# A change to a kernel

A Trainium2 kernel in Tile for eight cores. Each change is traced through the code before it is run; then its result is given, and at the end why.

## The inputs

From the reference program:

~~~python
kernel_name = 'mk_seq_postln_d2_jaxref_r8_a54be9'
~~~

The reference program's inputs, by name, type and shape, before any split over the cores:

~~~text
L0_attn_x: bfloat16 [2, 512, 512]
L0_attn_wq: bfloat16 [512, 4096]
L0_attn_wk: bfloat16 [512, 1024]
L0_attn_wv: bfloat16 [512, 1024]
L0_attn_wo: bfloat16 [4096, 512]
L0_ffn_W_gate: bfloat16 [1376, 512]
L0_ffn_W_up: bfloat16 [1376, 512]
L0_ffn_W_down: bfloat16 [512, 1376]
L1_attn_Wq: bfloat16 [512, 512]
L1_attn_Wk: bfloat16 [512, 128]
L1_attn_Wv: bfloat16 [512, 128]
L1_attn_Wo: bfloat16 [512, 512]
L1_ffn_weight: bfloat16 [512, 512]
L1_ffn_lora_A: bfloat16 [8, 512, 16]
L1_ffn_lora_B: bfloat16 [8, 16, 512]
L1_ffn_gw1: bfloat16 [32, 512]
L1_ffn_gb1: bfloat16 [32]
L1_ffn_ln_gamma: bfloat16 [32]
L1_ffn_ln_beta: bfloat16 [32]
L1_ffn_gw2: bfloat16 [8, 32]
L1_ffn_gb2: bfloat16 [8]
~~~

## The kernel

This version passes the check below.

~~~python
import math
import ml_dtypes
import numpy as np
import concourse.bass as bass
from concourse import mybir
from concourse.kernels.custom_comms.mesh import (
    tile_mesh_allgather_device,
    tile_mesh_alltoall_device,
)
A = mybir.AluOpType
AF = mybir.ActivationFunctionType
AX = mybir.AxisListType
BF = mybir.dt.bfloat16
F32 = mybir.dt.float32
F16 = mybir.dt.float16
RG = [list(range(8))]
ALL8 = ("core_a", "core_b", "hbm")
NEG = -1.0e30
EPS = 1e-5
def input_shard_spec():
    return {
        "L0_attn_wq": (None, ALL8),
        "L0_attn_wk": (None, ALL8),
        "L0_attn_wv": (None, ALL8),
        "L0_ffn_W_gate": ("core_a", ("core_b", "hbm")),
        "L0_ffn_W_up": ("core_a", ("core_b", "hbm")),
        "L0_ffn_W_down": (("core_b", "hbm"), "core_a"),
        "L1_ffn_weight": (ALL8, None),
    }
def _bits(a, half):
    a = a.astype(np.float32)
    return a.astype(np.float16).view(ml_dtypes.bfloat16) if half else a.astype(ml_dtypes.bfloat16)
def _consts():
    parts, off, n = [], {}, 0
    def add(name, a, half=True):
        nonlocal n
        off[name] = (n, n + a.shape[1], half)
        parts.append(_bits(a, half))
        n += a.shape[1]
    p = np.arange(128)
    add("ident", np.eye(128), False)
    add("ident16", np.eye(128))
    r0 = np.zeros((128, 128))
    for d in range(64):
        r0[d + 64, d] = -1.0
        r0[d, d + 64] = 1.0
    add("rot0", r0)
    r1 = np.zeros((128, 128))
    for j in range(4):
        for d in range(8):
            r1[32 * j + d + 8, 32 * j + d] = -1.0
            r1[32 * j + d, 32 * j + d + 8] = 1.0
    add("rot1", r1)
    q, k = p[:, None], p[None, :]
    prev = np.where(k > q, 0.0, NEG)
    own = np.where(k <= q, 0.0, NEG)
    add("mask", np.concatenate([prev, own], 1), False)
    pos = np.arange(512)[None, :]
    inv = 10000.0 ** (-(np.arange(128) % 64) / 64.0)
    add("cos0", np.cos(pos * inv[:, None]))
    add("sin0", np.sin(pos * inv[:, None]))
    kneg = np.zeros((128, 128))
    kneg[0, 16::32] = -1.0
    add("kneg", kneg)
    pick = np.zeros((128, 128))
    for j in range(4):
        pick[32 * j:32 * j + 16] = np.tile(np.repeat(np.eye(16), 4, 1), (1, 2))
    add("pick", pick, False)
    add("experts", np.tile(np.repeat(np.arange(8), 16)[None, :], (128, 1)))
    return np.concatenate(parts, 1), off
def _rank_consts():
    out, off = [], {}
    for r in range(8):
        parts, n = [], 0
        def add(name, a, half=True):
            nonlocal n
            off[name] = (n, n + a.shape[1], half)
            parts.append(_bits(a, half))
            n += a.shape[1]
        pos = np.tile(8 * np.arange(64) + r, 2)
        inv = 1.0 / 500000.0 ** (np.arange(0, 16, 2) / 16.0)
        cos = np.zeros((128, 128))
        sin = np.zeros((128, 128))
        for j in range(4):
            for d in range(16):
                cos[32 * j + d] = np.cos(pos * inv[d % 8])
                sin[32 * j + d] = np.sin(pos * inv[d % 8])
            cos[32 * j + 16] = 1.0
        add("cos1", np.repeat(cos, 4, 1))
        add("sin1", np.repeat(sin, 4, 1))
        add("cosk", cos)
        add("sink", sin)
        kk = (8 * np.arange(16)[None, :] + np.arange(8)[:, None]).reshape(-1)
        qq = 8 * np.arange(16) + r
        mask = np.zeros((128, 128))
        for j in range(4):
            mask[32 * j:32 * j + 16] = np.where(kk[None, :] <= qq[:, None], 0.0, NEG)
        add("mask", mask, False)
        out.append(np.concatenate(parts, 1))
    return np.stack(out), off
def kernel(tc, ins, outs):
    nc = tc.nc
    V, S, G, T = nc.vector, nc.scalar, nc.gpsimd, nc.tensor
    out = outs[0]
    cdata, co = _consts()
    rdata, ro = _rank_consts()
    cdram = nc.inline_tensor(cdata, name="kconst")
    rdram = nc.inline_tensor(rdata, name="krank")
    pool_cm = tc.sbuf_pool(name="main", bufs=1)
    work_cm = tc.sbuf_pool(name="work", bufs=2)
    with pool_cm as pool, work_cm as work:
        l0_cm = tc.sbuf_pool(name="l0", bufs=1)
        l0 = l0_cm.__enter__()
        ones = pool.tile([128, 128], BF, name="ones")
        ones4 = pool.tile([128, 512], BF, name="ones4")
        ones16 = pool.tile([1, 128], F16, name="ones16")
        G.memset(ones16[:], 1.0)
        V.memset(ones[:], 1.0)
        V.memset(ones4[:], 1.0)
        pid = nc.sync.partition_id()
        x_sb = l0.tile([128, 8, 512], BF, name="x_sb")
        xv = ins["L0_attn_x"][:, :, :].rearrange("b (n p) d -> p (b n) d", p=128)
        consts = pool.tile([128, cdata.shape[1]], BF, name="consts")
        nid = co["ident16"][1]
        wk = l0.tile([128, 4, 128], BF, name="wk")
        wv = l0.tile([128, 4, 128], BF, name="wv")
        wq = l0.tile([128, 4, 512], BF, name="wq")
        nc.scalar.dma_start(out=consts[:, 0:nid], in_=cdram[:, 0:nid])
        nc.sync.dma_start(out=x_sb[:, 0:2], in_=xv[:, 0:2])
        nc.sync.dma_start(out=x_sb[:, 2:4], in_=xv[:, 2:4])
        nc.sync.dma_start(out=x_sb[:, 4:6], in_=xv[:, 4:6])
        nc.scalar.dma_start(out=wk[:], in_=ins["L0_attn_wk"][:, :].rearrange("(c p) n -> p c n", p=128))
        nc.scalar.dma_start(out=wq[:], in_=ins["L0_attn_wq"][:, :].rearrange("(c p) n -> p c n", p=128))
        nc.sync.dma_start(out=consts[:, nid:], in_=cdram[:, nid:])
        nc.sync.dma_start(out=x_sb[:, 6:8], in_=xv[:, 6:8])
        nc.sync.dma_start(out=wv[:], in_=ins["L0_attn_wv"][:, :].rearrange("(c p) n -> p c n", p=128))
        def C(name):
            a, b, half = co[name]
            return consts[:, a:b].bitcast(F16) if half else consts[:, a:b]
        ident = C("ident")
        ident16 = C("ident16")
        wg = l0.tile([128, 2, 6, 128], BF, name="wg")
        wd = l0.tile([128, 6, 128], BF, name="wd")
        w1 = l0.tile([64, 512], BF, name="w1")
        G.memset(wd[:, 5], 0.0)
        for m, nm in enumerate(("L0_ffn_W_gate", "L0_ffn_W_up")):
            src = ins[nm]
            nc.sync.dma_start(out=wg[:, m, 0:5], in_=src[0:640, :].rearrange("(k p) d -> p k d", p=128))
            nc.sync.dma_start(out=wg[0:48, m, 5], in_=src[640:688, :])
        nc.sync.dma_start(out=wd[:, 0:5], in_=ins["L0_ffn_W_down"][:, 0:640].rearrange("p (k f) -> p k f", k=5))
        nc.sync.dma_start(out=wd[:, 5, 80:128], in_=ins["L0_ffn_W_down"][:, 640:688])
        nc.sync.dma_start(out=w1[:], in_=ins["L1_ffn_weight"][:, :])
        x_own = pool.tile([128, 512], BF, name="x_own")
        nc.sync.dma_start(
            out=x_own[:],
            in_=ins["L0_attn_x"][:, :, :].rearrange("b (i r) d -> r (b i) d", r=8)[bass.ds(pid, 1)].rearrange("r p d -> (r p) d"),
        )
        wo = pool.tile([128, 32, 512], BF, name="wo")
        wov = ins["L0_attn_wo"][:, :].rearrange("(r h p) n -> p h r n", h=4, p=128)
        wo_rh = wo[:].rearrange("p (r h) n -> p h r n", h=4)
        for h in range(4):
            nc.sync.dma_start(out=wo_rh[:, h], in_=wov[:, h])
        rconst = pool.tile([128, rdata.shape[2]], BF, name="rconst")
        wq1r = pool.tile([128, 4, 512], BF, name="wq1r")
        wk1r = pool.tile([128, 4, 128], BF, name="wk1r")
        wv1 = pool.tile([128, 4, 128], BF, name="wv1")
        wo1 = pool.tile([128, 4, 512], BF, name="wo1")
        lA = pool.tile([128, 4, 8, 16], BF, name="lA")
        lB = pool.tile([128, 512], BF, name="lB")
        gw1 = pool.tile([32, 512], BF, name="gw1")
        gw2 = pool.tile([8, 32], BF, name="gw2")
        gvec = pool.tile([32, 2], BF, name="gvec")
        gvecf = pool.tile([32, 2], F32, name="gvecf")
        brow = pool.tile([1, 40], BF, name="brow")
        def RC(name):
            a, b, half = ro[name]
            return rconst[:, a:b].bitcast(F16) if half else rconst[:, a:b]
        def late_loads(after):
            first = nc.sync.dma_start(out=wq1r[:], in_=ins["L1_attn_Wq"][:, :].rearrange("(c p) n -> p c n", p=128))
            tc.add_manual_dep(
                first.ins, after.ins.name,
                mybir.DependencyInfo(mybir.DependencyClass.Sync, mybir.DependencyReason.DATA))
            with tc.issue_after(first.ins):
                nc.sync.dma_start(out=wk1r[:], in_=ins["L1_attn_Wk"][:, :].rearrange("(c p) n -> p c n", p=128))
                nc.sync.dma_start(out=wv1[:], in_=ins["L1_attn_Wv"][:, :].rearrange("(c p) n -> p c n", p=128))
                nc.sync.dma_start(out=rconst[:], in_=rdram[bass.ds(pid, 1), :, :].rearrange("r p n -> (r p) n"))
                wo1v = ins["L1_attn_Wo"][:, :].rearrange("(g j h d) n -> j h d g n", j=2, h=4, d=16)
                for j in range(2):
                    for h in range(4):
                        nc.sync.dma_start(out=wo1[32 * h + 16 * j:32 * h + 16 * j + 16], in_=wo1v[j, h])
                for c in range(4):
                    nc.sync.dma_start(out=lA[:, c], in_=ins["L1_ffn_lora_A"][:, 128 * c:128 * c + 128, :].rearrange("e p r -> p e r"))
                nc.sync.dma_start(out=lB[:], in_=ins["L1_ffn_lora_B"][:, :, :].rearrange("e r n -> (e r) n"))
                nc.sync.dma_start(out=gw1[:], in_=ins["L1_ffn_gw1"][:, :])
                nc.sync.dma_start(out=gw2[:], in_=ins["L1_ffn_gw2"][:, :])
                nc.sync.dma_start(out=gvec[:, 0:1], in_=ins["L1_ffn_ln_gamma"][:].unsqueeze(1))
                nc.sync.dma_start(out=gvec[:, 1:2], in_=ins["L1_ffn_ln_beta"][:].unsqueeze(1))
                nc.sync.dma_start(out=brow[:, 0:32], in_=ins["L1_ffn_gb1"][:].unsqueeze(0))
                nc.sync.dma_start(out=brow[:, 32:40], in_=ins["L1_ffn_gb2"][:].unsqueeze(0))
        mhalf = pool.tile([128, 1], F32, name="mhalf")
        G.memset(mhalf[:], -0.5)
        mhalf2 = pool.tile([128, 1], F32, name="mhalf2")
        wq1 = pool.tile([128, 4, 2, 4, 4, 32], BF, name="wq1")
        wk1 = pool.tile([128, 4, 2, 4, 32], BF, name="wk1")
        G.memset(wq1[:].rearrange("p a b c d e -> p (a b c d e)"), 0.0)
        G.memset(wk1[:].rearrange("p a b c d -> p (a b c d)"), 0.0)
        mpad = pool.tile([128, 2, 4, 128], F16, name="mpad")
        G.memset(mpad[:].rearrange("p a b c -> p (a b c)"), 0.0)
        ksend = pool.tile([128, 2, 128], F16, name="ksend")
        vsend = pool.tile([128, 8, 17], F16, name="vsend")
        G.memset(vsend[:, :, 16], 1.0)
        def mm(o, l, r, start, stop, **kw):
            return T.matmul(o, l, r, start=start, stop=stop, **kw)
        def keep_warm(dst, k, after):
            with tc.issue_after(after.ins):
                for _ in range(k):
                    mm(dst, ones[:], ones4[:], True, True, skip_group_check=True)
        def halves(t):
            return [t[:, 0:256], t[:, 256:512]]
        def layernorm(ys, outs, split=False):
            st = work.tile([128, 2, 6], F32, tag="ln_st2")
            mv = work.tile([128, 2], F32, tag="ln_mv")
            ve = work.tile([128, 1], F32, tag="ln_ve")
            rs = work.tile([128, 1], F32, tag="ln_rs")
            for hf in range(2):
                V.bn_stats(st[:, hf], ys[hf])
            V.bn_aggr(mv[:], st[:])
            V.tensor_scalar(ve[:], mv[:, 1:2], EPS, None, A.add)
            last = G.tensor_tensor(rs[:], ve[:], mhalf[:], A.pow)
            if split:
                nb = work.tile([128, 1], F32, tag="ln_nb")
                V.scalar_tensor_tensor(nb[:], mv[:, 0:1], -1.0, rs[:], A.mult, A.mult)
                S.activation(outs[0], ys[0], AF.Identity, bias=nb[:], scale=rs[:])
            else:
                V.tensor_scalar(outs[0], ys[0], mv[:, 0:1], rs[:], A.subtract, A.mult)
            V.tensor_scalar(outs[1], ys[1], mv[:, 0:1], rs[:], A.subtract, A.mult)
            return last
        def transpose_x(xn, banks, xT):
            for hf in range(2):
                ps = banks[hf].rearrange("p (c t) -> p c t", c=2)
                for c in range(2):
                    T.transpose(ps[:, c], xn[hf][:, 128 * c:128 * c + 128], ident16)
                (S.copy, V.tensor_copy)[hf](xT[:, 2 * hf:2 * hf + 2], ps)
        def mm2(ys, l, r, start, stop):
            for hf in range(2):
                last = mm(ys[hf], l, r[:, 256 * hf:256 * hf + 256], start, stop)
            return last
        def emit_out(xn):
            ov = out[:, :, :].rearrange("b (i r) d -> (b i) r d", r=8)
            for hf in range(2):
                cols = slice(256 * hf, 256 * hf + 256)
                res = l1.tile([128, 8, 256], BF, name=f"res{hf}")
                tile_mesh_allgather_device(
                    tc, res[:], xn[hf], "R p f -> S p R f", replica_groups=RG, stream=f"out{hf}")
                (nc.sync, nc.scalar)[hf].dma_start(out=ov[:, :, cols], in_=res[:])
        xT = l0.tile([128, 4, 1024], BF, name="xT")
        qT = l0.tile([128, 4, 1024], F16, name="qT")
        kT = l0.tile([128, 1024], F16, name="kT")
        Vs = l0.tile([128, 8, 128], F16, name="Vs")
        wsend = l0.tile([128, 2400], BF, name="wsend")
        wallA = pool.tile([128, 8, 1376], BF, name="wallA")
        wallB = pool.tile([128, 8, 1024], BF, name="wallB")
        gu = wallA[:].rearrange("p r (m f) -> p r m f", m=2)
        dT = wallB[:, :, 0:768].rearrange("p r (k f) -> p r k f", k=6)
        wT = wallB[:, :, 768:1024].rearrange("p r (k f) -> p r k f", k=4)
        gw1T = pool.tile([128, 4, 32], BF, name="gw1T")
        gw2T = pool.tile([32, 8], BF, name="gw2T")
        asend = [l0.tile([128, 8, 128], F16, name=f"asend{p}") for p in range(3)]
        last_send = [l0.tile([128, 8, 64], F16, name=f"last_send{p}") for p in range(2)]
        arecv = [l0.tile([128, 8, 128], F16, name=f"arecv{p}") for p in range(4)]
        sc0 = 1.0 / math.sqrt(128.0)
        with tc.psum_pool(name="ps0", bufs=1) as pp:
            def tp_tile():
                return pp.tile([128, 512], BF, name="tp", tag="tp", bufs=2)[:]
            def mm_tile():
                return pp.tile([128, 512], F32, name="mm", tag="mm", bufs=2)
            def s_tile():
                return pp.tile([128, 512], F32, name="s", tag="s", bufs=2)
            def warm(k):
                for _ in range(k):
                    mm(wps[:], ones[:], ones4[:], True, True)
            wps = pp.tile([128, 512], F32, name="o", tag="o", bufs=2)
            def x_block(n):
                ps = tp_tile()
                for c in range(4):
                    T.transpose(ps[:, 128 * c:128 * c + 128], x_sb[:, n, 128 * c:128 * c + 128], ident)
                src = ps.rearrange("p (c t) -> p c t", c=4)
                dst = xT[:, :, 128 * n:128 * n + 128]
                if n % 2 == 0:
                    V.tensor_copy(dst, src)
                else:
                    S.copy(dst, src)
            def project(ps, w, hf):
                for c in range(4):
                    mm(ps, w(c), xT[:, c, 512 * hf:512 * hf + 512], c == 0, c == 3)
            def rope(ps, dst, hf, scale, add_engine):
                qs = work.tile([128, 512], F16, tag="qs")
                t1 = work.tile([128, 512], F16, tag="t1")
                t2 = work.tile([128, 512], F16, tag="t2")
                S.activation(qs[:], ps, AF.Copy, scale=scale)
                V.tensor_tensor(t1[:], qs[:], C("cos0"), A.mult)
                def rest():
                    rot = mm_tile()
                    mm(rot[:], C("rot0"), qs[:], True, True)
                    V.tensor_tensor(t2[:], rot[:], C("sin0"), A.mult)
                    add_engine.tensor_tensor(dst, t1[:], t2[:], A.add)
                return rest
            def k_piece(hf):
                ps = s_tile()
                project(ps[:], lambda c: wk[:, c], hf)
                return rope(ps[:], kT[:, 512 * hf:512 * hf + 512], hf, 1.0, V)
            def q_piece(h, hf, first=False):
                ps = s_tile() if first else mm_tile()
                project(ps[:], lambda c: wq[:, c, 128 * h:128 * h + 128], hf)
                return rope(ps[:], qT[:, h, 512 * hf:512 * hf + 512], hf, sc0, V if first else G)
            def v_piece(g):
                ps = s_tile()
                for n in range(4):
                    for c in range(4):
                        b = 4 * g + n
                        mm(ps[:, 128 * n:128 * n + 128], xT[:, c, 128 * b:128 * b + 128], wv[:, c], c == 0, c == 3)
                S.copy(Vs[:, 4 * g:4 * g + 4].rearrange("p a b -> p (a b)"), ps[:])
            def w_piece(i):
                ps = tp_tile()
                copy = S.copy if i % 2 else V.tensor_copy
                if i < 2:
                    for k in range(4):
                        T.transpose(ps[:, 128 * k:128 * k + 128], wg[:, i, k], ident)
                    copy(wsend[:, 688 * i:688 * i + 512], ps)
                elif i == 2:
                    for m in range(2):
                        T.transpose(ps[:, 256 * m:256 * m + 128], wg[:, m, 4], ident)
                        T.transpose(ps[:, 256 * m + 128:256 * m + 176], wg[0:48, m, 5], ident[0:48, 0:48])
                    copy(
                        wsend[:, 0:1376].rearrange("p (m f) -> p m f", m=2)[:, :, 512:688],
                        ps.rearrange("p (m f) -> p m f", m=2)[:, :, 0:176])
                elif i == 3:
                    for k in range(4):
                        T.transpose(ps[:, 128 * k:128 * k + 128], wd[:, k], ident)
                    copy(wsend[:, 1376:1888], ps)
                else:
                    for k in range(4, 6):
                        T.transpose(ps[:, 128 * k - 512:128 * k - 384], wd[:, k], ident)
                    for c in range(4):
                        T.transpose(ps[:, 256 + 64 * c:320 + 64 * c], w1[:, 128 * c:128 * c + 128], ident[0:64, 0:64])
                    return copy(wsend[:, 1888:2400], ps)
            units = [(h, m) for h in range(4) for m in range(4)]
            state = {}
            def block_lo(m, i):
                return 128 if m % 2 == 0 and i == 0 else 0
            def scores(u):
                h, m = units[u]
                s = s_tile()
                sv = s[:].rearrange("p (a b) -> p a b", a=2)
                negm = work.tile([128, 2], F32, tag="negm", bufs=4)
                sums = work.tile([128, 2], F32, tag="sums", bufs=4)
                rec = work.tile([128, 2], F32, tag="rec", bufs=4)
                for i in range(2):
                    n, lo = 2 * m + i, block_lo(m, i)
                    mm(sv[:, i, lo:256], qT[:, h, 128 * n:128 * n + 128], kT[:, 128 * n - 128 + lo:128 * n + 128], True, True)
                ms = work.tile([128, 2, 256], F32, tag="ms", bufs=3)
                P = work.tile([128, 2, 256], F16, tag="P", bufs=3)
                Pn = work.tile([128, 2, 256], F16, tag="Pn", bufs=4)
                for i in range(2):
                    lo = block_lo(m, i)
                    V.tensor_tensor_reduce(
                        ms[:, i, lo:256], sv[:, i, lo:256], C("mask")[:, lo:256], -1.0, 3.0e38, A.add, A.min, negm[:, i:i + 1])
                for i in range(2):
                    lo = block_lo(m, i)
                    S.activation(P[:, i, lo:256], ms[:, i, lo:256], AF.Exp, bias=negm[:, i:i + 1], scale=-1.0, accum_out=sums[:, i:i + 1])
                V.reciprocal(rec[:], sums[:])
                for i in range(2):
                    lo = block_lo(m, i)
                    if u >= 13 and i == 1:
                        V.tensor_scalar(Pn[:, i, lo:256], P[:, i, lo:256], rec[:, i:i + 1], None, A.mult)
                    else:
                        G.tensor_scalar(Pn[:, i, lo:256], P[:, i, lo:256], rec[:, i:i + 1], 1.0, A.mult, A.mult)
                state[u] = Pn
            def probs_T(u):
                h, m = units[u]
                Pn = state[u]
                pt = tp_tile()
                pt = pt.bitcast(F16)
                o = block_lo(m, 0)
                PT = work.tile([128, 512], F16, tag="PT", bufs=3)
                for i in range(2):
                    for k in range(block_lo(m, i) // 128, 2):
                        c = 256 * i + 128 * k
                        T.transpose(pt[:, c:c + 128], Pn[:, i, 128 * k:128 * k + 128], ident16)
                V.tensor_copy(PT[:, o:], pt[:, o:])
                state[u] = PT
            def context(u):
                h, m = units[u]
                PT = state.pop(u)
                o = pp.tile([128, 512], F32, name="o", tag="o", bufs=2)[:, 0:256]
                for i in range(2):
                    lo = block_lo(m, i) // 128
                    for k in range(lo, 2):
                        c = 256 * i + 128 * k
                        mm(o[:, 128 * i:128 * i + 128], Vs[:, 2 * m + i - 1 + k], PT[:, c:c + 128], k == lo, k == 1)
                dst, at = (asend[h], 32 * m) if h < 3 else (last_send[m // 2], 32 * (m % 2))
                state["mark"] = S.copy(
                    dst[:].rearrange("p r f -> p f r")[:, at:at + 32, :], o.rearrange("p (i r) -> p i r", r=8))
            def out_proj(a, b, hfs=(0, 1)):
                for hf in hfs:
                    for k in range(a, b):
                        h, r = divmod(k, 8)
                        last = mm(
                            yps[hf], arecv[h][:, r, :],
                            wo[:, 4 * r + h, 256 * hf:256 * hf + 256], False, k == 31)
                return last
            warm(7)
            for n in range(4):
                x_block(n)
                warm(1)
            rest = [k_piece(0), q_piece(0, 0, True)]
            rest.pop(0)()
            for n in range(4, 6):
                x_block(n)
            rest.pop(0)()
            v_piece(0)
            for n in range(6, 8):
                x_block(n)
            kr = k_piece(1)
            fill = {
                0: lambda: (kr(), v_piece(1), w_piece(0)),
                1: lambda: (w_piece(1), w_piece(2)),
                7: lambda: w_piece(3),
                9: lambda: w_piece(4),
            }
            pieces = {0: (0, 1), 1: (1, 0), 3: (1, 1), 5: (2, 0), 7: (2, 1), 8: (3, 0), 10: (3, 1)}
            pend = None
            before = {16: (9, 12), 17: (12, 14), 18: (14, 16), 19: (16, 18)}
            after = {12: (0, 2), 13: (2, 5), 14: (5, 7), 15: (7, 9)}
            def iteration(t):
                nonlocal pend
                if t < 16:
                    scores(t)
                if pend:
                    pend()
                    pend = None
                if t in pieces:
                    pend = q_piece(*pieces[t])
                if t in fill:
                    fill[t]()
                if t == 2:
                    tile_mesh_allgather_device(
                        tc, wallA[:], wsend[:, 0:1376], "R p f -> S p R f", replica_groups=RG, stream="weights")
                if t == 9:
                    tile_mesh_allgather_device(
                        tc, wallB[:], wsend[:, 1376:2400], "R p f -> S p R f", replica_groups=RG, stream="weights2")
                if t in before:
                    out_proj(*before[t])
                if 3 <= t < 19:
                    probs_T(t - 3)
                if t >= 4:
                    context(t - 4)
                if t in after:
                    out_proj(*after[t])
                if t in (17, 19):
                    hf = (t - 17) // 2
                    tile_mesh_alltoall_device(
                        tc, arecv[3][:, :, 64 * hf:64 * hf + 64], last_send[hf][:], replica_groups=RG, stream=f"last{hf}")
                elif t >= 7 and t % 4 == 3:
                    g = (t - 7) // 4
                    tile_mesh_alltoall_device(tc, arecv[g][:], asend[g][:], replica_groups=RG, stream=f"heads{g}")
            for t in range(12):
                iteration(t)
            yps = [mm_tile()[:, 0:256] for _ in range(2)]
            mm2(yps, ident, x_own[:], True, False)
            with tc.manual_schedule(engines={mybir.EngineType.PE}):
                for t in range(12, 20):
                    iteration(t)
            late_loads(state["mark"])
            out_proj(18, 24)
            keep_warm(s_tile()[:], 8, out_proj(24, 32))
            x1 = pool.tile([128, 512], F16, name="x1")
            ln1 = layernorm(yps, halves(x1), split=True)
            x1T = pool.tile([128, 4, 128], F16, name="x1T")
            transpose_x(halves(x1), [tp_tile().bitcast(F16)[:, 0:256] for _ in range(2)], x1T)
        l0_cm.__exit__(None, None, None)
        l1_cm = tc.sbuf_pool(name="l1", bufs=1, reuse_waits="tile")
        l1 = l1_cm.__enter__()
        with tc.psum_pool(name="ps1", bufs=1, reuse_waits="tile") as pp:
            yps = [pp.tile([128, 256], F32, name=f"y{hf}", tag=f"y{hf}")[:] for hf in range(2)]
            mm2(yps, ident, x1[:], True, False)
            hT = l1.tile([128, 12, 128], F16, name="hT")
            for g in range(3):
                pg = pp.tile([128, 4, 128], F32, tag="g", bufs=2)
                pu = pp.tile([128, 4, 128], F32, tag="u", bufs=2)
                for m, ps in enumerate((pg, pu)):
                    for q in range(4):
                        fh, k = divmod(4 * g + q, 6)
                        lo = 128 * k if k < 5 else 560
                        for c in range(4):
                            mm(ps[:, q], gu[:, 4 * fh + c, m, lo:lo + 128], x1T[:, c], c == 0, c == 3)
                sg = work.tile([128, 512], F16, tag="sg")
                S.activation(sg[:], pg[:].rearrange("p a b -> p (a b)"), AF.Silu)
                V.tensor_tensor(hT[:, 4 * g:4 * g + 4].rearrange("p a b -> p (a b)"), pu[:].rearrange("p a b -> p (a b)"), sg[:], A.mult)
                for hf in range(2):
                    for q in range(4):
                        fh, k = divmod(4 * g + q, 6)
                        last = mm(
                            yps[hf], hT[:, 4 * g + q], dT[:, 4 * fh + 2 * hf:4 * fh + 2 * hf + 2, k, :], False, g == 2 and q == 3)
            wps = pp.tile([128, 4, 128], F32, tag="u", bufs=2)
            keep_warm(wps[:].rearrange("p a b -> p (a b)"), 8, last)
            x2 = l1.tile([128, 512], F16, name="x2")
            layernorm(yps, halves(x2), split=True)
            x2T = l1.tile([128, 4, 128], F16, name="x2T")
            gps = pp.tile([128, 512], BF, tag="gw")
            for c in range(4):
                T.transpose(gps[:, 32 * c:32 * c + 32], gw1[:, 128 * c:128 * c + 128], ident[0:32, 0:32])
            T.transpose(gps[0:32, 128:136], gw2[:], ident[0:8, 0:8])
            V.tensor_copy(gw1T[:].rearrange("p a b -> p (a b)"), gps[:, 0:128])
            V.tensor_copy(gw2T[:], gps[0:32, 128:136])
            banks = [
                pp.tile([128, 1024], F16, name="tpa", tag="tp")[:, 0:256],
                pp.tile([128, 4, 128], F32, name="tpb", tag="g", bufs=2)[:].rearrange("p a b -> p (a b)").bitcast(F16)[:, 0:256],
            ]
            transpose_x(halves(x2), banks, x2T)
        with tc.issue_after(ln1.ins):
            for c in range(4):
                for kvh in range(2):
                    G.tensor_copy(
                        wq1[:, c, kvh, :, :, 0:16],
                        wq1r[:, c].rearrange("p (v j h d) -> p v h j d", v=2, j=4, h=4)[:, kvh],
                    )
                G.tensor_copy(wk1[:, c, :, :, 0:16], wk1r[:, c].rearrange("p (v j d) -> p v j d", v=2, j=4))
            PT1 = l1.tile([128, 8, 2, 256], F16, name="PT1")
            PT23 = l1.tile([128, 8, 2, 256], F16, name="PT23")
            for t in (PT1, PT23):
                G.memset(t[:, :, :, 0:64].rearrange("p a b c -> p (a b) c"), 0.0)
            G.tensor_copy(gvecf[:], gvec[:])
        kall = [l1.tile([128, 8, 128], F16, name=f"kall{kvh}") for kvh in range(2)]
        vall = l1.tile([128, 8, 136], F16, name="vall")
        kP = l1.tile([128, 2, 8, 128], F16, name="kP")
        q1T = l1.tile([128, 2, 512], F16, name="q1T")
        qaT = l1.tile([128, 2, 512], F16, name="qaT")
        with tc.psum_pool(name="ps2", bufs=1, reuse_waits="tile") as pp:
            def k_half(kvh):
                kps = pp.tile([128, 128], F32, tag=f"k{kvh}")
                mm(kps[:], C("kneg")[0:1, :], ones16[0:1, :], True, False)
                for c in range(4):
                    mm(kps[:], wk1[:, c, kvh].rearrange("p a b -> p (a b)"), x2T[:, c], False, c == 3)
                ks = work.tile([128, 128], F16, tag="ks")
                S.copy(ks[:], kps[:])
                kr = pp.tile([128, 128], F32, tag="kr")
                mm(kr[:], C("rot1"), ks[:], True, True)
                t1 = work.tile([128, 128], F16, tag="kt1")
                t2 = work.tile([128, 128], F16, tag="kt2")
                V.tensor_tensor(t1[:], ks[:], RC("cosk"), A.mult)
                V.tensor_tensor(t2[:], kr[:], RC("sink"), A.mult)
                V.tensor_tensor(ksend[:, kvh], t1[:], t2[:], A.add)
                tile_mesh_allgather_device(
                    tc, kall[kvh][:], ksend[:, kvh], "R p f -> S p R f", replica_groups=RG, stream=f"keys{kvh}")
            def values():
                vps = pp.tile([128, 128], F32, tag="v")
                for c in range(4):
                    mm(vps[:], x2T[:, c], wv1[:, c], c == 0, c == 3)
                V.tensor_copy(vsend[:, :, 0:16], vps[:].rearrange("p (k d) -> p k d", k=8))
                tile_mesh_allgather_device(
                    tc, vall[:], vsend[:].rearrange("p k d -> p (k d)"), "R (q i) f -> S (R i) q f",
                    sizes={"q": 8, "i": 16}, replica_groups=RG, stream="values")
            def q_half(kvh):
                qps = pp.tile([128, 512], F32, tag="q", bufs=2)
                qv = qps[:].rearrange("p (t h) -> p h t", h=4)
                for h in range(4):
                    for c in range(4):
                        mm(qv[:, h], wq1[:, c, kvh, h].rearrange("p a b -> p (a b)"), x2T[:, c], c == 0, c == 3)
                qs = work.tile([128, 512], F16, tag="qs")
                S.activation(qs[:], qps[:], AF.Copy, scale=0.25)
                rot = pp.tile([128, 512], F32, tag="rot", bufs=2)
                mm(rot[:], C("rot1"), qs[:], True, True)
                t1 = work.tile([128, 512], F16, tag="t1")
                t2 = work.tile([128, 512], F16, tag="t2")
                if kvh == 0:
                    V.tensor_tensor(t1[:], qs[:], RC("cos1"), A.mult)
                    V.tensor_tensor(t2[:], rot[:], RC("sin1"), A.mult)
                    V.tensor_tensor(q1T[:, kvh], t1[:], t2[:], A.add)
                else:
                    rs = work.tile([128, 512], F16, tag="rots")
                    S.copy(rs[:], rot[:])
                    G.tensor_tensor(t1[:], qs[:], RC("cos1"), A.mult)
                    G.tensor_tensor(t2[:], rs[:], RC("sin1"), A.mult)
                    G.tensor_tensor(q1T[:, kvh], t1[:], t2[:], A.add)
            k_half(0)
            q_half(0)
            k_half(1)
            values()
            for kvh in range(2):
                (V.tensor_copy, S.copy)[kvh](
                    kP[:, kvh].rearrange("p q (r i) -> p q r i", r=8),
                    kall[kvh][:].rearrange("p r (q i) -> p q r i", q=8),
                )
            q_half(1)
        PT0 = l1.tile([128, 8, 512], F16, name="PT0")
        ctxn = l1.tile([128, 4, 8, 16], F16, name="ctxn")
        ctxT = l1.tile([128, 4, 128], F16, name="ctxT")
        with tc.psum_pool(name="ps3", bufs=1, reuse_waits="tile") as pp:
            def a_tile():
                return pp.tile([128, 2, 512], F32, name="A", tag="A", bufs=2)
            def b_tile():
                return pp.tile([128, 2, 512], F32, name="B", tag="B", bufs=2)
            def max_tile(kvh, gs, jp):
                a = a_tile()
                segs, o = [], 0
                for g in gs:
                    segs.append((g, o))
                    o += 128 * (g + 1)
                for x, (g, o) in enumerate(segs):
                    for b in range(2):
                        for jj in range(2):
                            rows = slice(64 * jp + 32 * jj, 64 * jp + 32 * jj + 32)
                            mm(a[64 * b:64 * b + 64, jj, o + 128 * g:o + 128 * g + 128], C("pick")[rows, 0:64], RC("mask")[rows],
                               x == 0, True, tile_position=(64 * jp + 32 * jj, 64 * b), skip_group_check=True)
                for (g, o) in segs:
                    for b in range(2):
                        for jj in range(2):
                            j = 2 * jp + jj
                            mm(a[64 * b:64 * b + 64, jj, o:o + 128 * (g + 1)],
                               q1T[32 * j:32 * j + 32, kvh, 256 * b + 64 * g:256 * b + 64 * g + 64],
                               kP[32 * j:32 * j + 32, kvh, 4 * b:4 * b + g + 1, :],
                               False, True, tile_position=(32 * j, 64 * b), skip_group_check=True)
                for (g, o) in segs:
                    dst = mpad[:, kvh, g].rearrange("p (j d) -> p j d", j=4)[:, 2 * jp:2 * jp + 2, 16:17]
                    V.tensor_reduce(dst, a[:, :, o:o + 128 * (g + 1)], AX.X, A.max)
            def max_T(kvh, jp):
                mt = a_tile()
                mtb = mt[:, 0].bitcast(F16)[:, 0:512].rearrange("p (b g c) -> p b g c", b=2, g=4)
                rows = slice(64 * jp, 64 * jp + 64)
                for g in range(4):
                    T.transpose(mtb[rows, :, g], mpad[:, kvh, g, rows], ident16, tile_position=(0, 64 * jp))
                V.tensor_tensor(qaT[rows, kvh], q1T[rows, kvh], mt[rows, 0].bitcast(F16)[:, 0:512], A.add)
            def sc2(o, kvh, j, b, kb):
                mm(o, kP[32 * j:32 * j + 32, kvh, 4 * b + kb, :],
                   qaT[32 * j:32 * j + 32, kvh, 256 * b + 64 * kb:256 * b + 256],
                   False, True, tile_position=(32 * j, 0), skip_group_check=True)
            def mask2(o, j, start):
                rows = slice(32 * j, 32 * j + 32)
                mm(o, RC("mask")[rows], C("pick")[rows], start, True, tile_position=(32 * j, 0), skip_group_check=True)
            def exp_tile(kvh, jp, i, ring=b_tile):
                t = ring()
                at = slice(4 * kvh + 2 * jp, 4 * kvh + 2 * jp + 2)
                for jj in range(2):
                    j = 2 * jp + jj
                    if i == 0:
                        mask2(t[:, jj].rearrange("p (b c) -> p b c", b=2)[:, :, 0:64], j, True)
                    elif i == 1:
                        mask2(t[:, jj, 0:384].rearrange("p (b c) -> p b c", b=2)[:, :, 0:64], j, True)
                    else:
                        for b in range(2):
                            mask2(t[:, jj, 192 * b:192 * b + 128], j, b == 0)
                for b in range(2):
                    for jj in range(2):
                        j = 2 * jp + jj
                        if i == 0:
                            sc2(t[:, jj, 256 * b:256 * b + 256], kvh, j, b, 0)
                        elif i == 1:
                            sc2(t[:, jj, 192 * b:192 * b + 192], kvh, j, b, 1)
                        else:
                            sc2(t[:, jj, 192 * b:192 * b + 64], kvh, j, b, 3)
                            sc2(t[:, jj, 192 * b + 64:192 * b + 192], kvh, j, b, 2)
                if i == 0:
                    return S.activation(PT0[:, at], t[:], AF.Exp)
                else:
                    return S.activation(
                        (PT1, PT23)[i - 1][:, at, :, 64:256], t[:, :, 0:384].rearrange("p j (b c) -> p j b c", b=2), AF.Exp)
            def pv(kvh, jp, ring):
                t = ring()
                o = t[:, 0, 0:136].rearrange("p (j x f) -> p j x f", j=2, x=4)
                first = True
                kv0 = 4 * kvh + 2 * jp
                def one(dst, kv, l, b, kb):
                    nonlocal first
                    mm(dst, l, vall[:, 4 * b + kb, 17 * kv:17 * kv + 17], first, True, skip_group_check=True)
                    first = False
                for j in range(2):
                    kv = kv0 + j
                    for b in range(2):
                        for hf in range(2):
                            one(o[:, j, 2 * b + hf], kv, PT0[:, kv, 256 * b + 128 * hf:256 * b + 128 * hf + 128], b, 0)
                for j in range(2):
                    kv = kv0 + j
                    for b in range(2):
                        one(o[:, j, 2 * b], kv, PT1[:, kv, b, 0:128], b, 1)
                        one(o[:, j, 2 * b + 1], kv, PT1[:, kv, b, 128:256], b, 1)
                for j in range(2):
                    kv = kv0 + j
                    for b in range(2):
                        one(o[:, j, 2 * b + 1], kv, PT23[:, kv, b, 0:128], b, 3)
                        one(o[:, j, 2 * b + 1], kv, PT23[:, kv, b, 128:256], b, 2)
                rec = work.tile([128, 2, 4], F32, tag="rec1")
                V.reciprocal(rec[:], o[:, :, :, 16])
                V.tensor_tensor(
                    ctxn[:, :, kv0:kv0 + 2, :].rearrange("p x j d -> p j x d"), o[:, :, :, 0:16],
                    rec[:].unsqueeze(3).to_broadcast([128, 2, 4, 16]), A.mult)
                return t[:, 1]
            def context_T(n, o):
                for x in range(4):
                    for h in range(4):
                        mm(o[32 * h:32 * h + 32, 32 * x:32 * x + 32], ctxn[:, x, 2 * n:2 * n + 2].rearrange("p j d -> p (j d)"),
                           ident16[:, h::4], True, True, tile_position=(0, 32 * h), skip_group_check=True)
                V.tensor_copy(ctxT[:, n], o[:, 0:128])
            def wo_step(n):
                mm2(yps, ctxT[:, n], wo1[:, n], False, False)
            groups = [(kvh, jp) for kvh in range(2) for jp in range(2)]
            parts = ((1,), (0, 2), (3,))
            with tc.manual_schedule(engines={mybir.EngineType.PE}):
                def step(n, x):
                    if n < 4:
                        max_tile(groups[n][0], parts[x], groups[n][1])
                for x in range(3):
                    step(0, x)
                step(1, 0)
                max_T(*groups[0])
                step(1, 1)
                for n, g in enumerate(groups[:2]):
                    exp_tile(*g, 0)
                    step(n + 1, 2)
                    if n == 0:
                        exp_tile(*g, 1)
                        step(n + 2, 0)
                    else:
                        pv(*groups[n - 1], ring=b_tile)
                        step(n + 2, 0)
                        exp_tile(*g, 1)
                    max_T(*groups[n + 1])
                    step(n + 2, 1)
                    exp_tile(*g, 2)
                exp_tile(*groups[2], 0)
                step(3, 2)
                exp_tile(*groups[2], 1)
                exp_tile(*groups[2], 2)
                max_T(*groups[3])
                pv(*groups[1], ring=a_tile)
                exp_tile(*groups[3], 0)
                exp_tile(*groups[3], 1)
                pv(*groups[2], ring=a_tile)
                ct = a_tile()
                context_T(0, ct[:, 0, 0:128])
                last_exp = exp_tile(*groups[3], 2)
                context_T(1, ct[:, 0, 128:256])
                yps = [t[:, 0, 0:256] for t in (a_tile(), b_tile())]
                mm2(yps, ident, x2[:], True, False)
                context_T(2, ct[:, 1, 0:128])
                o3 = pv(*groups[3], ring=b_tile)
                wo_step(0)
                wo_step(1)
                context_T(3, o3)
                for hf in range(2):
                    for n in (2, 3):
                        mm(yps[hf], ctxT[:, n], wo1[:, n, 256 * hf:256 * hf + 256], False, n == 3)
            with tc.issue_after(last_exp.ins):
                S.activation(mhalf2[:], mhalf[:], AF.Sigmoid)
            x3 = l1.tile([128, 512], F16, name="x3")
            layernorm(yps, halves(x3), split=True)
            x3T = l1.tile([128, 4, 128], F16, name="x3T")
            transpose_x(halves(x3), [t[:, 0].bitcast(F16)[:, 0:256] for t in (a_tile(), b_tile())], x3T)
        with tc.psum_pool(name="ps4", bufs=1, reuse_waits="tile") as pp:
            def pe_order():
                return tc.manual_schedule(engines={mybir.EngineType.PE})
            yps = [pp.tile([128, 256], F32, name=f"y{hf}", tag=f"y{hf}")[:] for hf in range(2)]
            def main_path(c):
                for hf in range(2):
                    mm(yps[hf], x3T[:, c], wT[:, 4 * hf:4 * hf + 4, c, :], False, False)
            with pe_order():
                hp = pp.tile([128, 32], F32, tag="hp")
                mm(hp[:], ones[0:1, :], brow[:, 0:32], True, False)
                for c in range(4):
                    mm(hp[:], x3T[:, c], gw1T[:, c], False, c == 3)
                mm2(yps, ident, x3[:], True, False)
                main_path(0)
                st = work.tile([128, 6], F32, tag="ln_st")
                mv = work.tile([128, 2], F32, tag="ln_mv")
                ve = work.tile([128, 1], F32, tag="ln_ve")
                rs = work.tile([128, 1], F32, tag="ln_rs")
                V.bn_stats(st[:], hp[:])
                V.bn_aggr(mv[:], st[:])
                V.tensor_scalar(ve[:], mv[:, 1:2], EPS, None, A.add)
                G.tensor_tensor(rs[:], ve[:], mhalf[:], A.pow)
                hn = work.tile([128, 32], F16, tag="hn")
                V.tensor_scalar(hn[:], hp[:], mv[:, 0:1], rs[:], A.subtract, A.mult)
                hTp = pp.tile([32, 128], F16, tag="hTp")
                T.transpose(hTp[:], hn[:], ident16)
                hTs = work.tile([32, 128], F16, tag="hTs")
                S.activation(hTs[:], hTp[:], AF.Relu, bias=gvecf[:, 1:2], scale=gvecf[:, 0:1])
                gp = pp.tile([128, 8], F32, tag="gp")
                mm(gp[:], ones[0:1, :], brow[:, 32:40], True, False)
                main_path(1)
                mm(gp[:], hTs[:], gw2T[:], False, True)
                v8 = work.tile([128, 8], F32, tag="v8")
                i8 = work.tile([128, 8], mybir.dt.uint32, tag="i8")
                V.max(v8[:], gp[:])
                V.max_index(i8[:], v8[:], gp[:])
                oh = work.tile([128, 2, 128], BF, tag="oh")
                V.tensor_tensor(
                    oh[:], C("experts").unsqueeze(1).to_broadcast([128, 2, 128]),
                    i8[:, 0:2].unsqueeze(2).to_broadcast([128, 2, 128]), A.is_equal)
                tmp = pp.tile([128, 128], F32, tag="tmp")
                for c in range(4):
                    mm(tmp[:], lA[:, c].rearrange("p e r -> p (e r)"), x3T[:, c], c == 0, c == 3)
                tmps = work.tile([128, 128], F32, tag="tmps")
                S.activation(tmps[:], tmp[:], AF.Copy, scale=1.0 / 16.0)
                cp = pp.tile([128, 2], F32, tag="cp")
                for k in range(2):
                    mm(cp[:, k:k + 1], oh[:, k], ones[:, 0:1], True, True)
                csend = work.tile([128, 2], F32, tag="csend")
                V.tensor_copy(csend[:], cp[:])
                g2 = work.tile([128, 2], F32, tag="g2")
                for k in range(2):
                    S.activation(g2[:, k:k + 1], v8[:, 1 - k:2 - k], AF.Sigmoid, bias=v8[:, k:k + 1], scale=-1.0)
                wx = work.tile([128, 2, 128], F16, tag="wx")
                wtp = pp.tile([128, 2, 128], F32, tag="wtp")
                tw = work.tile([128, 2, 128], F16, tag="tw")
                for k in range(2):
                    V.tensor_scalar(wx[:, k], oh[:, k], g2[:, k:k + 1], None, A.mult)
                    mm(wtp[:, k], wx[:, k], ident16, True, True)
                main_path(2)
                main_path(3)
            call = l1.tile([128, 8, 2], F32, name="call")
            tile_mesh_allgather_device(tc, call[:], csend[:], "R p f -> S p R f", replica_groups=RG)
            V.tensor_tensor(tw[:], wtp[:], tmps[:].unsqueeze(1).to_broadcast([128, 2, 128]), A.mult)
            cnt = work.tile([128, 2], F32, tag="cnt")
            V.tensor_reduce(cnt[:], call[:].rearrange("p r k -> p k r"), AX.X, A.add)
            al = work.tile([128, 2], F32, tag="al")
            V.tensor_scalar(al[:], cnt[:], 384.0, None, A.is_le)
            tw0 = work.tile([128, 128], F16, tag="tw0")
            V.tensor_scalar(tw0[:], tw[:, 0], al[:, 0:1], None, A.mult)
            tws = work.tile([128, 128], F16, tag="tws")
            V.scalar_tensor_tensor(tws[:], tw[:, 1], al[:, 1:2], tw0[:], A.mult, A.add)
            mm2(yps, tws[:], lB[:], False, True)
            x4 = [l1.tile([128, 256], BF, name=f"x4{hf}") for hf in range(2)]
            layernorm(yps, [t[:] for t in x4])
        emit_out([t[:] for t in x4])
        l1_cm.__exit__(None, None, None)
~~~

## The check

Each version is built for the chip and then run in the instruction-level simulator with its race detector on. The run must end, and the outputs must be finite and agree with the reference within bounds. A version can fail by a data race, a semaphore race, a deadlock, NaN or inf, wrong values, a read of memory that it has not written, or a refusal by the build. The simulator fills memory that was never written with NaN and refuses most reads of bytes that still belong to an earlier tile. Tile gives a tile its slot at its first write; tiles of one tag take their slots in the order in which the code first writes them, while other ready work may be reordered; a deadlock over slots is found when the kernel is built.

## Change 1, to the kernel above

~~~diff
--- before.py
+++ after.py
@@ -602,7 +602,9 @@
             def b_tile():
                 return pp.tile([128, 2, 512], F32, name="B", tag="B", bufs=2)
             def max_tile(kvh, gs, jp):
-                a = a_tile()
+                t = a = a_tile()
+                if gs == (1,):
+                    a = t[:, 0].rearrange("p (j c) -> p j c", j=2)
                 segs, o = [], 0
                 for g in gs:
                     segs.append((g, o))
@@ -624,13 +626,14 @@
                 for (g, o) in segs:
                     dst = mpad[:, kvh, g].rearrange("p (j d) -> p j d", j=4)[:, 2 * jp:2 * jp + 2, 16:17]
                     V.tensor_reduce(dst, a[:, :, o:o + 128 * (g + 1)], AX.X, A.max)
-            def max_T(kvh, jp):
-                mt = a_tile()
-                mtb = mt[:, 0].bitcast(F16)[:, 0:512].rearrange("p (b g c) -> p b g c", b=2, g=4)
+                return t
+            def max_T(kvh, jp, t):
+                mt = t[:, 1].bitcast(F16)[:, 0:512]
+                mtb = mt.rearrange("p (b g c) -> p b g c", b=2, g=4)
                 rows = slice(64 * jp, 64 * jp + 64)
                 for g in range(4):
                     T.transpose(mtb[rows, :, g], mpad[:, kvh, g, rows], ident16, tile_position=(0, 64 * jp))
-                V.tensor_tensor(qaT[rows, kvh], q1T[rows, kvh], mt[rows, 0].bitcast(F16)[:, 0:512], A.add)
+                V.tensor_tensor(qaT[rows, kvh], q1T[rows, kvh], mt[rows], A.add)
             def sc2(o, kvh, j, b, kb):
                 mm(o, kP[32 * j:32 * j + 32, kvh, 4 * b + kb, :],
                    qaT[32 * j:32 * j + 32, kvh, 256 * b + 64 * kb:256 * b + 256],
@@ -708,30 +711,30 @@
             with tc.manual_schedule(engines={mybir.EngineType.PE}):
                 def step(n, x):
                     if n < 4:
-                        max_tile(groups[n][0], parts[x], groups[n][1])
+                        return max_tile(groups[n][0], parts[x], groups[n][1])
                 for x in range(3):
                     step(0, x)
-                step(1, 0)
-                max_T(*groups[0])
+                t = step(1, 0)
+                max_T(*groups[0], t)
                 step(1, 1)
                 for n, g in enumerate(groups[:2]):
                     exp_tile(*g, 0)
                     step(n + 1, 2)
                     if n == 0:
                         exp_tile(*g, 1)
-                        step(n + 2, 0)
+                        t = step(n + 2, 0)
                     else:
                         pv(*groups[n - 1], ring=b_tile)
-                        step(n + 2, 0)
+                        t = step(n + 2, 0)
                         exp_tile(*g, 1)
-                    max_T(*groups[n + 1])
+                    max_T(*groups[n + 1], t)
                     step(n + 2, 1)
                     exp_tile(*g, 2)
                 exp_tile(*groups[2], 0)
                 step(3, 2)
                 exp_tile(*groups[2], 1)
                 exp_tile(*groups[2], 2)
-                max_T(*groups[3])
+                max_T(*groups[3], a_tile())
                 pv(*groups[1], ring=a_tile)
                 exp_tile(*groups[3], 0)
                 exp_tile(*groups[3], 1)
~~~

### Trace

1. Diff, in order.
- `max_tile` first hunk: for `gs == (1,)`, `a` becomes a [128,2,256] view of bank 0 of the "A" tile, so both `jj` planes share one 2 KiB bank. Other parts keep one bank per `jj`.
- Second hunk: `max_tile` returns `t`; `max_T` takes `t` and puts its transposes in `t[:, 1]`, the second bank, instead of a new A tile.
- Third hunk: `step` returns the tile; `max_T` of groups 0, 1 and 2 gets the tile of `step(n+1, 0)`; group 3 gets `a_tile()`. The A ring ("A", bufs 2) loses three allocations.

2. Shapes. `t[:, 0]` is 512 fp32 columns; `(j c)` with j=2 gives c=256. With gs=(1,), o=0, the mask goes to `a[.., jj, 128:256]`, the scores to `a[.., jj, 0:256]`. Byte range: jj=0 at 0..1023, jj=1 at 1024..2047 of the bank. No overrun. The reduce takes `a[:, :, 0:256]` to a [128,2,1] destination, the same shape as before. In `max_T`, `mt` is F16 [128,512], from 1 KiB of bank 1; `mtb[rows, :, g]` is 64 partitions by 2 by 64, matching the 128 transposed columns. All four g fill all 512 columns of `rows` before the add reads `mt[rows]`, so no unwritten byte is read.

3. Slots and deadlock? PE order: step(0,0) slot 0, step(0,1) slot 1, step(0,2) slot 0, step(1,0) slot 1, max_T(0) in slot 1 bank 1, step(1,1) slot 0, step(1,2) slot 1. `max_T(0)` needs the group 0 reduces of steps (0,0) to (0,2), all issued earlier on PE; step(1,2) needs slot 1's reduce and the `qaT` add, both fed by earlier PE work. Middle trip: step(2,0) slot 0 with max_T(1), step(2,1) slot 1, step(2,2) slot 0, step(3,0) slot 1 with max_T(2), step(3,1) slot 0, step(3,2) slot 1. Last: max_T(3) slot 0, then `pv(..., ring=a_tile)` slot 1. Each wait is on a tile whose readers depend only on earlier PE instructions. No cycle.

4. Could the transposes in bank 1 collide with the VectorE reduce of the same tile? The reduce for gs=(1,) now reads bank 0 only; the transposes write bank 1. Different banks do not collide, and the later add is a tracked read after write. Closed by `mt = t[:, 1]`.

5. Accumulation bits. For gs=(1,), x is only 0, so `x == 0` sets start on all four mask matmuls: b=0 jj=0, b=0 jj=1, b=1 jj=0, b=1 jj=1. Before the change the two `jj` were in different banks. The Trainium skill's PSUM page states that a `first_mm` matmul clears the bits of the whole 2 KiB bank on the quadrants it writes. So (b=0, jj=1) clears the bits of (b=0, jj=0) at columns 128:256, and the jj=0 score matmul, with start False, overwrites the mask there. The same holds for b=1. The jj=0 maximum of g=1 therefore includes future keys.

6. Does that change the output? The maximum goes only to `mpad` column 16, then into `qaT` as a shift through the -1 of `kneg`. `exp_tile` applies its own mask through `mask2`, and `pv` divides by the sum from the ones column of `vall`. A shift that is too large cancels. For g=1 at least the 128 keys of block 0 are visible, so the false maximum comes from at most 127 more keys and normally exceeds the true one by little. Underflow in F16 is not ruled out. The mistake is real but weak in the output unless F16 underflows.

7. Row tiles. The masks use `tile_position=(64 * jp + 32 * jj, 64 * b)` and the scores `(32 * j, 64 * b)` with j = 2*jp + jj. For jp=0, jj=0 is row tile 0 and jj=1 row tile 32; for jp=1 they are 64 and 96. These are different row strips of the array, same column tile, issued one after the other. Before: `a[.., 0, ..]` and `a[.., 1, ..]` were separate banks. After: one bank, same partitions 64b..64b+63. Is anything between them? No wait: both are PE instructions inside `manual_schedule`, and both read inputs that are long ready.

8. The tensor engine page of the Trainium skill says that matmuls on different row groups run concurrently, starts about 4 ns apart. The PSUM page says that different row tiles may not access one bank at the same time, that software must keep them apart, and that two such writes to one bank and quadrant raise `PSUM_COLLISION`. Tile leaves two TensorE writes in queue order only, which is not enough across row tiles. Scores here stream 64 rows by 256 columns, far above the four-column size at which the error was raised.

9. Does any other matmul in the code put two row tiles in one bank? `exp_tile` keeps `t[:, jj]` per j; `context_T` varies only the column tile at row 0; `max_T` uses full-height contraction at row 0; gs=(0,2) and (3,) still use one bank per jj. The new view is the only place where row tiles share a bank, four times, once per group.

10. Weighing. The row-tile bank conflict occurs on the very first gs=(1,) part, step(0,0), on every schedule, since PE order is fixed and nothing separates the pair. The lost mask is certain too but cancels in the softmax unless F16 underflows. Slots, shapes and unwritten bytes are sound. The forecast is a PSUM bank conflict between unordered TensorE writes; the residual chance of passing is that the checker does not treat same-engine row tiles as concurrent.

Verdict before the run: it fails with a data race (chance of passing: 20 in 100).

### Result

The version failed with a data race.

~~~text
concourse.bass_interp.WorkerRaceCondition: Worker process crashed during simulation: 1 (exit code 1), 2 (exit code 1), 3 (exit code 1), 4 (exit code 1), 5 (exit code 1), 6 (exit code 1), 7 (exit code 1), 8 (exit code 1)
Worker 1 raised bass_rust.PsumBankConflict: PSUM bank conflict (core 0): PE WRITE(A_1416) and the earlier PE WRITE(A_1416) both use PSUM bank 0, partitions 0-31, and nothing orders them: the earlier instruction is PE instruction #1118 and engine PE is only synchronized with PE instructions through #1114. PSUM collision: two Tensor Engine matmuls from different row tiles (stationary operands at SBUF partitions 0 and 32, tiling mode 32x64) write the same PSUM bank quadrant (partitions 0-63 and 0-63) without ordering. The PE array runs different row tiles of one tiling mode concurrently; on trn2  [cut]
Prior Instruction I-1417 :  PE Matmult wait:S[DVE_88]>=125 out=[dt.float32@A_1416_set+128:[[1024, 64], [1, 128]]] in=[dt.bfloat16@rconst_143_set+1280:[[1408, 32], [1, 128]], dt.bfloat16@consts_112_set+1920:[[2176, 32], [1, 64]]] start_tensor_calc=True stop_tensor_calc=True tile_size=(32, 64) tile_position=(0, 0) ldweights=False  layer=timed_kernel
Current Instruction I-1418 :  PE Matmult out=[dt.float32@A_1416_set+384:[[1024, 64], [1, 128]]] in=[dt.bfloat16@rconst_143_set+46336:[[1408, 32], [1, 128]], dt.bfloat16@consts_112_set+71552:[[2176, 32], [1, 64]]] start_tensor_calc=True stop_tensor_calc=True tile_size=(32, 64) tile_position=(32, 0) ldweights=False  layer=timed_kernel
Prior Instruction Traceback:
File "kernel.py", line 716, in kernel
step(0, x)
File "kernel.py", line 714, in step
return max_tile(groups[n][0], parts[x], groups[n][1])
File "kernel.py", line 616, in max_tile
mm(a[64 * b:64 * b + 64, jj, o + 128 * g:o + 128 * g + 128], C("pick")[rows, 0:64
~~~

## Trying a fix

Steps 7 and 8 found it: in `A_1416`, I-1417 at `tile_position=(0, 0)` and I-1418 at `(32, 0)` are the `jj` masks of one bank, PE being synchronized only through #1114. Separate banks per `jj` also cure step 5; the transposes fit in bank 1's free upper half.

~~~diff
--- before.py
+++ after.py
@@ -604,6 +604,4 @@
             def max_tile(kvh, gs, jp):
                 t = a = a_tile()
-                if gs == (1,):
-                    a = t[:, 0].rearrange("p (j c) -> p j c", j=2)
                 segs, o = [], 0
                 for g in gs:
@@ -629,5 +627,5 @@
                 return t
             def max_T(kvh, jp, t):
-                mt = t[:, 1].bitcast(F16)[:, 0:512]
+                mt = t[:, 1].bitcast(F16)[:, 512:1024]
                 mtb = mt.rearrange("p (b g c) -> p b g c", b=2, g=4)
                 rows = slice(64 * jp, 64 * jp + 64)
~~~

Each `jj` has its own bank again, with fp32 columns 0:256 used; the transposes take columns 256:512 of bank 1, so the tile stays shared. New risk: transposes and the `jj=1` reduce share a bank. Tile serializes two engines there, and that reduce depends only on earlier PE work, so no cycle arises. The transposes clear accumulation bits only after that tile's last score matmul. Slot counts stay as traced. A pass is likely. Chance of passing: 90 in 100.

The patched version passed the check.

The run confirms that both `jj` planes build and run with a bank each, and that the transposes fit beside them; the patched version was not run on a chip. The patch cures the fault and keeps the shared tile. It gives up the one-bank view, and with it step 4's separation: in groups 0 to 2 the transposes of `max_T` now wait for the reduce of the tile they share, since both use bank 1.

## Why change 1 failed

The deciding rule is on the Trainium skill's PSUM page and in the message: different row tiles of one tiling mode may not write one bank quadrant at the same time, and queue order on TensorE does not keep them apart.

The passing kernel issues the same pairs of matmuls. There `a = a_tile()` protected them, since each plane `a[..., jj, ...]` is 512 fp32 columns, one bank per row tile.

A chip would meet this fault too: the PSUM page measured error 1004 at four or more fp32 columns per matmul, and each of these masks writes 128.

The trace in hindsight. Steps 7 and 8 decided it, and step 10 named the part, step(0,0), in which the run stopped.

Step 8 has a false count: "Scores here stream 64 rows by 256 columns". The streamed `kP` operand is 32 partitions by 256 columns; 64 is the output's partition count. The reported pair is also the masks, at 128 columns, still above four.

Step 6's "normally exceeds the true one by little" is a guess. The run stopped at the collision, so the effect of the lost mask in step 5 was never seen. The patched version does not have that second fault, since each `jj` again has its own bank to clear.

The result settles step 10's doubt whether the checker treats row tiles on one engine as concurrent: it does.

To carry over. When a change packs the outputs of row-tiled matmuls into a smaller PSUM view, check that outputs with different row positions in `tile_position` still land in different banks or quadrants, or that something stronger than queue order keeps them apart, and that no start flag clears the bits of a neighbour that is still accumulating.
